# A change to a kernel

A Trainium2 kernel in raw Bass. Each change is traced through the code before it is run; then its result is given, and at the end why.

## The inputs

From the reference program:

~~~python
kernel_name = 'mk_macaron_d1_jaxref_r8_05fe4f'
~~~

The reference program's inputs, by name, type and shape:

~~~text
L0_attn_x: float32 [8, 512, 128]
L0_attn_Wq: float32 [128, 128]
L0_attn_Wk: float32 [128, 64]
L0_attn_Wv: float32 [128, 64]
L0_attn_Wo: float32 [128, 128]
L0_attn_head_scales: float32 [8]
L0_attn_head_dirs: float32 [8, 3]
L0_ffn_gate_w: float32 [16, 128]
L0_ffn_w1: float32 [16, 128, 512]
L0_ffn_w2: float32 [16, 512, 128]
~~~

## The kernel

This version passes the check below. Parts that the changes do not touch are left out, as marked.

~~~python
from contextlib import ExitStack
import numpy as np
import concourse.bass as bass
from concourse import mybir
F32 = mybir.dt.float32
BF16 = mybir.dt.bfloat16
I32 = mybir.dt.int32
ALU = mybir.AluOpType
ACT = mybir.ActivationFunctionType
X = mybir.AxisListType.X
P = 128
B, T, D = 8, 512, 128
TOKENS = B * T
TILES = TOKENS // P
TB = T // P
H, KV, HD = 8, 4, 16
G = H // KV
SINKS = 4
E, FF = 16, 512
CAP = 320
# ... lines 21 to 23 left out
FC = FF // P
ROW = D + 4
MEAN, RSTD, WEIGHT, TOKEN = D, D + 1, D + 2, D + 3
NOWHERE = 8000.0
EPS = 1e-5
SCALE = 0.25
MASKED = -1e30
# ... lines 31 to 33 left out
KR = NP * HD
MR = KV * 3
# ... lines 36 to 39 left out
    def add(name, a):
        a = np.ascontiguousarray(a, np.float32).reshape(P, -1)
        tabs[name] = a
        cols[name] = a.shape[1]
# ... lines 44 to 65 left out
    own = np.where(p[None, :] <= q[:, None], 0.0, MASKED)
# ... lines 67 to 89 left out
        self.sem, self.base, self.local, self.turn = sem, 0, 0, None
    def enter(self, turn, per):
        self.base, self.local, self.turn, self.per = self.value(), 0, turn, per
    def leave(self, turns):
        assert self.local == self.per, (self.sem, self.local, self.per)
        self.base, self.local, self.turn = self.base + turns * self.per, 0, None
# ... lines 96 to 101 left out
class Bank:
    def __init__(self):
        self.last = None
    def take(self, eng, i, sem, reads, wait=lambda eng, s, value: eng.wait_ge(s, value)):
        if self.last is not None:
            s, value, at = self.last
            v = value(at if isinstance(at, int) == isinstance(i, int) else i - 1)
            if not isinstance(v, int) or v > 0:
                wait(eng, s, v)
        self.last = (sem, reads, i)
    def drain(self, eng, i):
        s, value, at = self.last
        eng.wait_ge(s, value(at if isinstance(at, int) else i - 1))
def macaron(nc, x, Wq, Wk, Wv, Wo, head_scales, head_dirs, gate_w, w1, w2, out):
# ... lines 116 to 131 left out
    with ctx:
        def sb(name, shape, dt=F32):
            return ctx.enter_context(nc.sbuf_tensor(name, shape, dt))
        def sem(name):
            return ctx.enter_context(nc.semaphore(name))
        cft = sb("cft", [P, cf.shape[1]])
        cht = sb("cht", [P, ch.shape[1]], BF16)
        tab = {k: cft[:, a:b] for k, (a, b) in at.items()}
        tab16 = {k: cht[:, a:b] for k, (a, b) in ath.items()}
        ident, identb = tab["ident"], tab16["identb"]
# ... lines 142 to 147 left out
        gwT = sb("gwT", [P, E])
# ... lines 149 to 153 left out
        stats = sb("stats", [P, TB, 6])
        mv = [sb(f"mv{i}", [P, TB, 2]) for i in range(2)]
        veps = sb("veps", [P, TB])
        rstd = [sb(f"rstd{i}", [P, TB]) for i in range(2)]
        nbias = sb("nbias", [P, TB])
        xn = sb("xn", [P, TB, D])
        xnT = sb("xnT", [P, TB, P])
        lmax = sb("lmax", [P, TB])
        ldiff = sb("ldiff", [P, TB, E])
        lexp = sb("lexp", [P, TB, E])
        lsum = sb("lsum", [P, TB])
        cand = sb("cand", [P, TB, E])
        first = sb("first", [P, TB])
        onehot = sb("onehot", [P, TB, E], BF16)
        place = sb("place", [P, TB, E])
        base = sb("base", [P, E])
        slot = sb("slot", [P, TB])
        limit = sb("limit", [P, TB])
        valid = sb("valid", [P, TB])
        tok_now = sb("tok_now", [P, TB])
        slot_i = [sb(f"slot_i{i}", [P, TB], I32) for i in range(2)]
        pay = [sb(f"pay{i}", [P, TB, ROW]) for i in range(2)]
# ... lines 176 to 213 left out
        pskT = sb("pskT", [H * SINKS, P])
        vsink = sb("vsink", [H * SINKS, G, P])
        probs = [sb(f"probs{i}", [P, KV, 2, G, P]) for i in range(2)]
        ou = sb("ou", [P, G, P])
        rden = sb("rden", [P, G, KV])
        on = sb("on", [P, D])
        oT = sb("oT", [P, P])
        sc = [ctx.enter_context(nc.psum_tensor(f"sc{i}", [P, 2, 512], F32)) for i in range(2)]
        b4, b5, b6, b7 = (ctx.enter_context(nc.psum_tensor(f"b{i}", [P, 512], F32)) for i in (4, 5, 6, 7))
# ... lines 223 to 242 left out
        r_var = sem("r_var")
        r_rstd = sem("r_rstd")
        r_shift = sem("r_shift")
        r_xn = sem("r_xn")
        r_turned = sem("r_turned")
        r_xnT = sem("r_xnT")
        r_logits = sem("r_logits")
        r_diff = sem("r_diff")
        r_exp = sem("r_exp")
        r_onehot = sem("r_onehot")
        r_rank = sem("r_rank")
        r_based = sem("r_based")
        r_slots = sem("r_slots")
        r_payx = sem("r_payx")
        scattered = [sem("scattered0"), sem("scattered1")]
# ... lines 258 to 293 left out
        ps_turned = sem("ps_turned")
        ps_copied = sem("ps_copied")
        st_ready = sem("st_ready")
        st_exp = sem("st_exp")
        pv_ready = sem("pv_ready")
        u_copied = sem("u_copied")
        u_turned = sem("u_turned")
        o_normed = sem("o_normed")
        o_turned = sem("o_turned")
        o_copied = sem("o_copied")
        wo_ready = sem("wo_ready")
        x_added = sem("x_added")
        N_WEIGHTS = 7
        ST = TB - 1
        def wait(eng, s, value):
            if not isinstance(value, int) or value > 0:
                eng.wait_ge(s, value)
        def wait_apart(eng, s, value):
            if isinstance(value, int):
                return wait(eng, s, value)
            value = eng.to_reg(value)
            eng.wait_ge(tables_in, 48)
            eng.wait_ge(s, value)
        def has(i, n):
            return not isinstance(i, int) or 0 <= i < n
# ... lines 319 to 337 left out
            for c, per in counts:
                c.leave((hi - lo) // 2)
            for i in range(hi, stop):
                step(i, i // 2, i % 2)
# ... lines 342 to 349 stand in the diff
            half, h = HD // 2, H + KV
            two = slice(2 * u, 2 * u + 2)
            v.tensor_tensor(roped[:, two], qkv[:, two], cos4[:, two].unsqueeze(2).to_broadcast([P, 2, h, HD]), ALU.mult)
            v.tensor_tensor(rtmp[:, two, :, 0:half], qkv[:, two, :, half:], sin4[:, two, 0:half].unsqueeze(2).to_broadcast([P, 2, h, half]), ALU.mult)
            link(v.tensor_tensor(rtmp[:, two, :, half:], qkv[:, two, :, 0:half], sin4[:, two, half:].unsqueeze(2).to_broadcast([P, 2, h, half]), ALU.mult))
            v.tensor_tensor(roped[:, two], roped[:, two], rtmp[:, two], ALU.add).then_inc(a_roped, 1)
        block = ctx.enter_context(nc.Block())
        @block.sync
        def _(sp):
# ... lines 359 to 361 left out
            sp.dma_start(cht[:, :], ch_d).then_inc(tables_in, 16)
# ... lines 363 to 374 left out
            sp.dma_start(wqkv[:, 0:D], Wq).then_inc(weights_in, 16)
            sp.dma_start(wqkv[:, D:D + KV * HD], Wk).then_inc(weights_in, 16)
            sp.dma_start(wqkv[:, D + KV * HD:2 * D], Wv).then_inc(weights_in, 16)
# ... lines 378 to 416 left out
            for b in range(B):
                wait(sp, x1_in, 16 * b)
# ... lines 419 to 421 left out
            for b in range(B):
                sp.wait_ge(x_added, TB * (b + 1))
                sp.dma_start(out_b[b], xall[:, TB * b:TB * (b + 1), :]).then_inc(out_written, 16)
            experts(1)
            for u in range(2):
                sp.wait_ge(e_scattered[u], 16 * PC * PAIRS)
        @block.tensor
# ... lines 429 to 465 stand in the diff
            def experts(phase):
                g0 = PAIRS * phase
                def turn_in(p):
                    g = p + g0
                    wait(pe, e_rows, (max(g - 2, g0) if isinstance(p, int) else g - 2) * PC)
                    for c in range(PC):
                        pe.wait_ge(e_xn, g * PC + (c + 1))
                        last = turn(b4[:, P * c:P * (c + 1)] if c < 4 else b5[:, 0:P], en[:, c, :], ident)
                    last.then_inc(e_turned, 1)
                def up(p, a):
# ... lines 476 to 479 left out
                    for f in range(FC):
                        wait(pe, e_gelu, (g * 2 + a - 1) * FC + f + 1)
                        mm(hid[f], w1s[a][:, P * f:P * (f + 1)], enT[:, :, HALF * a:HALF * (a + 1)],
                           start=True, stop=True).then_inc(e_hid, 1)
                def down(p, a):
                    g = p + g0
                    pe.wait_ge(w2_in[a], (g + 1) * 16)
                    wait(pe, e_yT[a], g)
                    for f in range(FC):
                        pe.wait_ge(e_gelu, (g * 2 + a) * FC + f + 1)
                        last = mm(yps[a], w2s[a][:, f, :], hT[a][:, f, :], start=(f == 0), stop=(f == FC - 1))
                    last.then_inc(e_yps[a], 1)
                def turn_back(p):
# ... lines 493 to 499 left out
                    for c in range(PC):
                        last = turn(b4[:, P * c:P * (c + 1)] if c < 4 else b5[:, 0:P], yT[:, c, :], ident)
# ... lines 502 to 535 left out
            def a_turn(bb, b):
                bank6.take(pe, b, a_xnT, lambda b: b + 4)
                for t in range(TB):
                    pe.wait_ge(a_xn, bb * TB + (t + 1))
                    last = turn(b6[:, P * t:P * (t + 1)], an[:, t, :], ident)
                last.then_inc(a_turned, 1)
            def a_project(bb, b, half):
                pe.wait_ge(a_xnT, bb + 1)
                bank6.take(pe, b, a_qkv_copied, lambda b: (b + 2) * 2 + half + 1)
                for u in range(2):
                    last = mm(b6[:, 2 * D * u:2 * D * (u + 1)], anT[:, 2 * half + u, :], wqkv[:, :],
                              start=(u == 0), stop=(u == 1), skip_group_check=True)
                last.then_inc(a_qkv, 1)
            def turn_q(n, t, bb, b, d):
                pe.wait_ge(a_stacked, bb * 2 + (t // 2 + 1))
                bank4.take(pe, b, q_copied, lambda b: b * TB + d + 1)
                for h in range(H):
                    last = turn(b4h[0:KR, P * h:P * (h + 1)], qs[:, t, h, :], identb)
                last.then_inc(q_turned, 1)
            def turn_k(n, t, b, d):
                bank4.take(pe, b, k_copied, lambda b: b * TB + d + 1)
                for j in range(KV):
                    last = turn(b4h[0:KR, P * j:P * (j + 1)], ks[:, t, j, :], identb)
                last.then_inc(k_turned, 1)
            def scores(n, t):
                pe.wait_ge(k_copied, n + 1)
                lo = 0 if t else P
                for h in range(2):
                    wait(pe, st_exp, n * 2 + h - 3)
                    for jj in range(2):
                        j = 2 * h + jj
                        bank = sc[h][:, jj, :].rearrange("p (g k) -> p g k", g=G)
                        for g in range(G):
                            last = mm(bank[:, g, lo:2 * P], qT[0:KR, j, g, t, :],
# ... lines 570 to 572 left out
            def sink_scores(t, b):
# ... lines 574 to 577 left out
                for h in range(H):
                    last = mm(cols[:, h, :], qT[0:KR, h // G, h % G, t, :], kT[0:KR, h // G, 0, 0:SINKS],
                              start=(t > 1 and h == 0), stop=(h == H - 1), skip_group_check=True)
                last.then_inc(sink_ready, 1)
            def turned_scores(n, t, h, more):
# ... lines 583 to 585 left out
                for jj in range(2):
                    j = 2 * h + jj
                    bank = sc[h][:, jj, :].rearrange("p (b g q) -> p b g q", b=2, g=G)
# ... lines 589 to 591 left out
                    for kb in range(lo, 2):
                        last = mm(bank[:, kb], kT[:, j, t - 1 + kb, :], qT[:, j, :, t, :], start=False, stop=(kb == 1), skip_group_check=True)
                last.then_inc(st_ready, 1)
            def turn_max(n, b, d):
                pe.wait_ge(nm_split, n + 1)
                bank6.take(pe, b, nm_copied, lambda b: b * TB + d + 1)
                for g in range(G):
                    last = turn(b6h[KR:KR + MR, P * g:P * (g + 1)], nm3[:, g].rearrange("p k c -> p (k c)"), identb)
                last.then_inc(nm_turned, 1)
            def turn_sinks(t, bb, b):
                pe.wait_ge(ps_exp, bb * ST + t)
                bank6.take(pe, b, ps_copied, lambda b: b * ST + t if t < ST else b * ST)
                turn(b6[0:H * SINKS, 0:P], psk[t % 2][:, :], ident).then_inc(ps_turned, 1)
# ... lines 605 to 609 left out
            def values(n, t, h, bb):
                if h == 0:
                    pe.wait_ge(v_copied, n + 1)
                    wait(pe, u_copied, n)
                pe.wait_ge(st_exp, n * 2 + h + 1)
                first = 0 if t else 1
                for kb in range(first, 2):
                    for j in (2 * h, 2 * h + 1):
                        last = mm(b5[2 * HD * j:2 * HD * (j + 1), 0:G * P], vaug[:, t - 1 + kb, j, :],
                                  probs[t % 2][:, j, kb].rearrange("p g q -> p (g q)"),
                                  start=(kb == first), stop=(t == 0 and kb == 1), skip_group_check=True)
                if h == 1:
                    if t:
                        pe.wait_ge(ps_copied, bb * ST + t)
                        pe.wait_ge(a_vsink, bb + 1)
                        for g in range(G):
                            last = mm(b5[:, P * g:P * (g + 1)], vsink[:, g, :], pskT[:, :], start=False, stop=(g == G - 1), skip_group_check=True)
                    last.then_inc(pv_ready, 1)
            def turn_sums(n, b, d):
                pe.wait_ge(u_copied, n + 1)
                bank6.take(pe, b, o_normed, lambda b: b * TB + d + 1)
                for g in range(G):
                    last = turn(b6[:, P * g:P * (g + 1)], ou[:, g, :], ident)
                last.then_inc(u_turned, 1)
            def turn_out(n, b, d):
                pe.wait_ge(o_normed, n + 1)
                bank4.take(pe, b, o_copied, lambda b: b * TB + d + 1)
                turn(b4[:, 0:P], on[:, :], ident).then_inc(o_turned, 1)
            def project(n, b, d):
                pe.wait_ge(o_copied, n + 1)
                bank7.take(pe, b, x_added, lambda b: b * TB + d + 1)
                mm(b7[:, 0:D], oT[:, :], wo[:, :], start=True, stop=True).then_inc(wo_ready, 1)
            def step(b):
                for t in range(TB):
                    k = b * TB + t
                    c, d, e, f = k + 1, k + 2, k - 1, k - 2
                    tc, td, te = (t + 1) % TB, (t + 2) % TB, (t - 1) % TB
# ... lines 647 to 657 left out
                    if has(f, TILES):
                        turn_sums(f, b, t - 2)
                    if has(k, TILES):
                        turned_scores(k, t, 0, has(c, TILES))
                    if has(e, TILES):
                        values(e, te, 0, be)
                    if has(d, TILES):
                        turn_k(d, td, b, t + 2)
                    if has(k, TILES):
# ... lines 667 to 674 stand in the diff
                        turn_out(f, b, t - 2)
# ... lines 676 to 682 stand in the diff
                        a_project(b + 2, b, t)
                        if t == 1 and isinstance(b, int) and b == -2:
                            warm(5)
                    if t == 3 and has(b + 3, B):
# ... lines 687 to 694 stand in the diff
            bank6.drain(pe, 0)
            bank7.drain(pe, 0)
            experts(1)
        @block.scalar
        def _(act):
            act.wait_ge(gw_turned, 1)
            nc.scalar.copy(gwT[:, :], b6[:, 0:E]).then_inc(gw_copied, 1)
            def normalise(n0, dst, r, nb, done, which=range(TB)):
                for t in which:
# ... lines 704 to 718 stand in the diff
                    normalise((k + 1) * TB, xn, rstd[(u + 1) % 2], nbias, r_xn)
                    r_copy(k + 1)
                if has(k, B):
                    r_exps(k)
                    wait_apart(act, x_in[u], j * 16 + 16)
                    wait_apart(act, scattered[u], j * (16 * TB))
                    nc.scalar.copy(pay[u][:, :, 0:D], tiles(k * TB, TB)).then_inc(r_payx, 1)
            sweep2(act, route_step, -1, R_LO, R_HI, B)
            def experts(phase):
                g0 = PAIRS * phase
                nc.scalar.activation(ready[:, phase:phase + 1], tab["ident"][:, 0:1], ACT.Gelu_apprx_tanh)
                def gelus(p, a):
                    g = p + g0
                    wait(act, e_yps[a], g)
# ... lines 733 to 735 left out
                def y_copy(p, a):
                    g = p + g0
                    act.wait_ge(e_yps[a], g + 1)
                    wait(act, e_back, g)
                    nc.scalar.copy(yT[:, :, HALF * a:HALF * (a + 1)], yps[a].rearrange("p (c q) -> p c q", c=PC)).then_inc(e_yT[a], 1)
# ... lines 741 to 750 left out
            nc.scalar.activation(ready[:, 2:3], tab["ident"][:, 0:1], ACT.Exp)
# ... lines 752 to 754 left out
            def qkv_copy(bb, half):
                act.wait_ge(a_qkv, bb * 2 + half + 1)
                wait(act, a_roped, bb * 2)
                ps = b6[:, :].rearrange("p (u h d) -> p u h d", u=2, d=HD)
# ... lines 759 to 777 stand in the diff
                                       b4h[0:KR, :].rearrange("r (h q) -> r h q", h=H)).then_inc(q_copied, 1)
                    for h in range(2):
                        if has(k, TILES):
                            act.wait_ge(st_ready, k * 2 + h + 1)
                            wait(act, pv_ready, k - 1)
                            if t:
                                nc.scalar.activation(probs[t % 2][:, 2 * h:2 * h + 2].rearrange("p j b g q -> p j (b g q)"),
                                                     sc[h][:], ACT.Exp).then_inc(st_exp, 1)
                            else:
                                nc.scalar.activation(probs[0][:, 2 * h:2 * h + 2, 1].rearrange("p j g q -> p j (g q)"),
                                                     sc[h][:, :, G * P:2 * G * P], ACT.Exp).then_inc(st_exp, 1)
                        if h == 0 and t == 2 and has(b + 3, B) and has(k, TILES):
                            a_norm_wait(b + 3)
                            normalise((b + 3) * TB, an, arstd, anbias, a_xn, (0, 1))
                        if h == 0 and t == 3 and has(b - 1, B):
                            r_norm_wait(b - 1 + B)
                            normalise((b - 1) * TB, xn, rstd[0], nbias, r_xn, (0, 1))
                        if h == 0 and has(d, TILES):
# ... lines 796 to 804 stand in the diff
                        else:
                            a_norm_wait(b + 3)
                            normalise((b + 3) * TB, an, arstd, anbias, a_xn)
                    if t == 3 and has(b - 1, B):
                        normalise((b - 1) * TB, xn, rstd[0], nbias, r_xn, (2, 3))
                    if has(c, TILES):
                        act.wait_ge(nm_turned, c + 1)
                        nc.scalar.copy(qT[KR:KR + MR, :, :, tc, :].rearrange("r k g q -> r g k q"),
                                       b6h[KR:KR + MR, 0:G * P].rearrange("r (g q) -> r g q", g=G).unsqueeze(2).to_broadcast([MR, G, KV, P])).then_inc(nm_copied, 1)
                        if tc:
                            act.wait_ge(ps_diff, b * ST + tc)
                            wait(act, ps_turned, b * ST + tc - 2)
                            nc.scalar.activation(psk[tc % 2][:, :], psd[:].rearrange("p h s -> p (h s)"), ACT.Exp).then_inc(ps_exp, 1)
                    if t < 2 and has(b + 2, B):
                        qkv_copy(b + 2, t)
                    if t == 3 and has(b - 1, B):
                        r_copy(b - 1 + B)
                    if t == 3 and has(b + 3, B):
                        act.wait_ge(a_turned, b + 4)
# ... lines 824 to 834 stand in the diff
            v = nc.vector
            chain = Count(vec_chain)
            def link(ins, wait=wait):
                ins.then_inc(vec_chain, 1)
                wait(dve, vec_chain, chain.up())
            def mark(ins):
                ins.then_inc(vec_chain, 1)
                return chain.up()
            def need(value):
                wait(dve, vec_chain, value)
            dve.wait_ge(tables_in, 48)
# ... lines 846 to 902 stand in the diff
                if has(k, B):
                    r_route(k, u, j * (16 * TB), b5)
                if has(k + 2, B):
                    dve.wait_ge(x_in[u], j * 16 + 32)
                    means((k + 2) * TB, stats, mv[u], veps, r_var)
                if has(k, B):
                    r_place(k, u)
            fresh_ranks()
            sweep2(dve, route_step, -2, R_LO, R_HI, B, [(chain, 2 * ROUTE_LINKS)])
            def experts(phase):
                g0 = PAIRS * phase
                def norm(p):
                    g = p + g0
                    dve.wait_ge(rows_in, (g + 1) * 16)
                    wait(dve, e_turned, g)
                    for c in range(PC):
                        r = rows[:, bass.ds(p, 1), c, :].rearrange("p a w -> p (a w)")
                        v.tensor_scalar(en[:, c, :], r[:, 0:D], r[:, MEAN:MEAN + 1], r[:, RSTD:RSTD + 1], ALU.subtract, ALU.mult).then_inc(e_xn, 1)
                def copy_in(p):
                    g = p + g0
                    dve.wait_ge(e_turned, g + 1)
                    wait(dve, e_hid, g * (2 * FC))
                    v.tensor_copy(enT[:, 0:4, :].rearrange("p c q -> p (c q)"), b4[:, :])
                    v.tensor_copy(enT[:, 4, :], b5[:, 0:P]).then_inc(e_xT, 1)
                def add_back(p, u, before):
                    g = p + g0
                    wait(dve, e_scattered[u], before * (16 * PC))
# ... lines 930 to 975 left out
            def bend(bb):
# ... lines 977 to 985 left out
                v.tensor_tensor(rest[:], roped[:], part1[:], ALU.subtract).then_inc(a_bent, 1)
            q5 = qs[:].rearrange("p t h (s d) -> p t h s d", s=NP)
            k5 = ks[:].rearrange("p t h (s d) -> p t h s d", s=NP)
            def stack(bb, half):
# ... lines 990 to 992 left out
                wait(dve, k_turned, (bb - 1) * TB + 2 * half + 2)
# ... lines 994 to 996 left out
                for t in (2 * half, 2 * half + 1):
# ... lines 998 to 1000 left out
                    ins = v.tensor_copy(k5[:, t, :, 0:5:4, :], part2[:, t, H:].unsqueeze(2).to_broadcast([P, KV, 2, HD]))
                ins.then_inc(a_stacked, 1)
            def add(n):
                dve.wait_ge(wo_ready, n + 1)
                xf = tiles(n, 1).rearrange("p a d -> p (a d)")
                v.tensor_tensor(xf, b7[:, 0:D], xf, ALU.add).then_inc(x_added, 1)
            def output(n):
                dve.wait_ge(u_turned, n + 1)
                o5 = b6[:, 0:G * P].rearrange("p (g j u d) -> p g j u d", g=G, u=2, d=HD)
                link(v.reciprocal(rden[:], o5[:, :, :, 1, 0]))
# ... lines 1011 to 1016 stand in the diff
                    c, f = k + 1, k - 2
                    if t == 1 and has(b, B):
                        dve.wait_ge(a_vs, b + 1)
                        wait(dve, pv_ready, b * TB)
                        v.tensor_tensor(vsink[:], b7[0:H * SINKS, 0:P].unsqueeze(1).to_broadcast([H * SINKS, G, P]),
                                        tab["own_head"][0:H * SINKS, :].rearrange("p (g c) -> p g c", g=G), ALU.mult).then_inc(a_vsink, 1)
                    if t == 2 and has(b + 3, B):
                        dve.wait_ge(a_rstd, b + 4)
                        shift(amv, arstd, anbias, a_shift)
                    if has(c, TILES):
# ... lines 1027 to 1034 stand in the diff
                        if has(b - 2, B):
                            r_route(b - 2 + B, b % 2, 16 * TB * (4 + (b - 2) // 2), b7, (mv[0], rstd[0]))
                    if t == 1:
                        if has(b + 3, B):
                            dve.wait_ge(x1_in, (b + 4) * 16)
                            wait(dve, a_xn, (b + 3) * TB)
                            means((b + 3) * TB, astats, amv, aveps, a_var)
# ... lines 1042 to 1048 stand in the diff
                            dve.wait_ge(r_xn, (b - 1 + B) * TB)
                            means((b - 1) * TB, stats, mv[0], veps, r_var)
                    if t == 3:
                        if has(b - 1, B):
                            r_shift_of(b - 1 + B, 0)
                        if isinstance(b, int) and b == -2:
                            dve.wait_ge(a_qkv_copied, 2)
                            rotate(v, link, 1)
                        if has(b + 2, B):
# ... lines 1058 to 1065 stand in the diff
            gp = nc.gpsimd
            chain = Count(pool_chain)
            def link(ins):
                ins.then_inc(pool_chain, 1)
                pool.wait_ge(pool_chain, chain.up())
            gp.memset(vaug[:, :, :, HD:2 * HD], 1.0)
            pool.wait_ge(tables_in, 48)
            def rstds(g, ve, r, var, done):
                pool.wait_ge(var, g + 1)
                gp.tensor_tensor(r[:, :], ve[:, :], tab["nhalf"], ALU.pow).then_inc(done, 1)
            def scatter(g, s, phase, which=range(TB)):
                wait_apart(pool, r_slots, g + 1)
                wait_apart(pool, r_payx, g + 1)
                for t in which:
                    gp.indirect_dma_start(out=slots_d[phase], out_offset=bass.IndirectOffsetOnAxis(ap=slot_i[s][:, t:t + 1], axis=0),
                                          in_=pay[s][:, t, :], in_offset=None, bounds_check=E * CAP - 1, oob_is_err=False).then_inc(scattered[s], 16)
# ... lines 1082 to 1100 left out
            def rope(bb):
                wait(pool, a_bent, bb)
                for u in range(1 if isinstance(bb, int) and bb == 0 else 2):
                    pool.wait_ge(a_qkv_copied, bb * 2 + u + 1)
                    rotate(gp, link, u)
            def step(b):
                for t in range(TB):
                    k = b * TB + t
                    d = k + 2
                    if has(d, TILES):
                        pool.wait_ge(a_qkv_copied, (b + (t + 2) // TB) * 2 + 2)
                        wait(pool, pv_ready, k)
                        gp.tensor_copy(vaug[:, (t + 2) % TB, :, 0:HD], vall[:, bass.ds(d, 1)].rearrange("p a k d -> p (a k) d")).then_inc(v_copied, 1)
                    if t == 1 and has(b + 3, B):
# ... lines 1115 to 1132 stand in the diff
_INS = ["L0_attn_x", "L0_attn_Wq", "L0_attn_Wk", "L0_attn_Wv", "L0_attn_Wo", "L0_attn_head_scales", "L0_attn_head_dirs",
        "L0_ffn_gate_w", "L0_ffn_w1", "L0_ffn_w2"]
def kernel(**inputs):
    import numpy as _np
    import concourse.bacc as _bacc
# ... lines 1138 to 1149 left out
~~~

## The check

Each version is built for the chip and then run in the instruction-level simulator with its race detector on. The run must end, and the outputs must be finite and agree with the reference within bounds. A version can fail by a data race, a semaphore race, a deadlock, NaN or inf, wrong values, a read of memory that it has not written, or a refusal by the build. The simulator fills memory that was never written with NaN and refuses most reads of bytes that still belong to an earlier tile. The race detector takes semaphore waits and drains, with what follows from them, as order. Queue order serves between TensorE's matmuls and transposes, except in the row-tile case below; on another engine it does not order a compute instruction's write after an earlier compute instruction's read, whatever the distance. It also counts as data races, when nothing orders them, two engines on one PSUM bank and 32-partition quadrant, reads included; two matmuls from different row tiles of one tiling mode into one bank and quadrant; and two Pool instructions in which different Q7 cores both read or both write the same 16 partitions, the cores being counted from each operand's start partition. A wait on an engine's compute instruction covers its earlier compute instructions. Most reads of SBUF or PSUM bytes last written under another tensor's name are refused, padding included.

## Change 1, to the kernel above

~~~diff
--- before.py
+++ after.py
@@ -342,8 +342,10 @@
         R_LO, R_HI = 2, B - 2
         E_LO, E_HI = 1, PAIRS - 1
         E2_LO, E2_HI = 2, PAIRS - 2
-        def last_batch(b):
-            return isinstance(b, int) and b == B
+        HALVES = (range(0, TB // 2), range(TB // 2, TB))
+        LAST = 2 * B - 1
+        def scattered_of(b):
+            return scattered[b % 2], 16 * TB * (4 + b // 2)
         def tiles(n, k):
             return xall[:, bass.ds(n, k), :]
         def rotate(v, link, u):
@@ -429,37 +431,38 @@
         def _(pe):
             mm, turn = nc.tensor.matmul, nc.tensor.transpose
             bank4, bank5, bank6, bank7 = Bank(), Bank(), Bank(), Bank()
-            def warm(n):
+            def warm(n, into=sc[1][:, 1, :]):
                 for _ in range(n):
-                    mm(sc[1][:, 1, :], identb, cht[:, 0:512], start=True, stop=True)
+                    mm(into, identb, cht[:, 0:512], start=True, stop=True)
             pe.wait_ge(tables_in, 48)
             bank6.take(pe, 0, gw_copied, lambda i: 1)
             turn(b6[:, 0:E], gw[:, :], ident[0:E, 0:E]).then_inc(gw_turned, 1)
-            def r_turn(g, i, g_of):
-                bank4.take(pe, i, r_xnT, lambda i: g_of(i) + 1)
-                for t in range(TB):
-                    pe.wait_ge(r_xn, g * TB + (t + 1))
-                    last = turn(b4[:, P * t:P * (t + 1)], xn[:, t, :], ident)
+            def r_turn(g, i, g_of, bank, ps, normed, ts=range(TB)):
+                bank.take(pe, i, r_xnT, lambda i: g_of(i) + 1)
+                for t in ts:
+                    pe.wait_ge(r_xn, normed + (t + 1))
+                    last = turn(ps[:, P * t:P * (t + 1)], xn[:, t, :], ident)
                 last.then_inc(r_turned, 1)
-            def r_logit(g, i, g_of, bank, ps):
+            def r_logit(g, i, g_of, bank, ps, ts=range(TB)):
                 pe.wait_ge(r_xnT, g + 1)
                 bank.take(pe, i, r_diff, lambda i: g_of(i) + 1)
-                for t in range(TB):
-                    last = mm(ps[:, E * t:E * (t + 1)], xnT[:, t, :], gwT[:, :], start=(t == 0), stop=(t == TB - 1), skip_group_check=True)
+                for t in ts:
+                    last = mm(ps[:, E * t:E * (t + 1)], xnT[:, t, :], gwT[:, :], start=(t == ts[0]), stop=(t == ts[-1]), skip_group_check=True)
                 last.then_inc(r_logits, 1)
-            def r_ranks(g, i, g_of):
+            def r_ranks(g, i, g_of, bank, ps, ts=range(TB)):
+                n = len(ts)
                 pe.wait_ge(r_onehot, g + 1)
-                bank7.take(pe, i, r_based, lambda i: g_of(i) + 1)
-                mm(b7[:, 0:TB * E], tab16["upto"], onehot[:].rearrange("p t e -> p (t e)"), start=True, stop=False, skip_group_check=True)
-                for t in range(TB):
-                    last = mm(b7[:, E * (t + 1):E * (TB + 1)].rearrange("p (t e) -> p t e", e=E), tab16["ones"],
-                              onehot[:, t:t + 1, :].to_broadcast([P, TB - t, E]), start=False, stop=(t == TB - 1), skip_group_check=True)
+                bank.take(pe, i, r_based, lambda i: g_of(i) + 1)
+                mm(ps[:, 0:n * E], tab16["upto"], onehot[:, ts[0]:ts[0] + n].rearrange("p t e -> p (t e)"), start=True, stop=False, skip_group_check=True)
+                for t in range(n):
+                    last = mm(ps[:, E * (t + 1):E * (n + 1)].rearrange("p (t e) -> p t e", e=E), tab16["ones"],
+                              onehot[:, ts[0] + t:ts[0] + t + 1, :].to_broadcast([P, n - t, E]), start=False, stop=(t == n - 1), skip_group_check=True)
                 last.then_inc(r_rank, 1)
             def route_step(k, j, u):
                 if has(k + 1, B):
-                    r_turn(k + 1, k, lambda i: i + 1)
+                    r_turn(k + 1, k, lambda i: i + 1, bank4, b4, (k + 1) * TB)
                 if has(k, B):
-                    r_ranks(k, k, lambda i: i)
+                    r_ranks(k, k, lambda i: i, bank7, b7)
                 if has(k + 1, B):
                     r_logit(k + 1, k, lambda i: i + 1, bank5, b5)
             sweep2(pe, route_step, -1, R_LO, R_HI, B)
@@ -667,8 +670,8 @@
                         turned_scores(k, t, 1, has(c, TILES))
                     if t == 0 and has(b - 2, B):
                         r_logit(b - 2 + B, b, lambda i: i - 2 + B, bank7, b7)
-                    if t == (1 if last_batch(b) else 2) and has(b - 2, B):
-                        r_ranks(b - 2 + B, b, lambda i: i - 2 + B)
+                    if t == 2 and has(b - 2, B):
+                        r_ranks(b - 2 + B, b, lambda i: i - 2 + B, bank7, b7)
                     if has(c, TILES):
                         turn_max(c, b, t + 1)
                     if has(f, TILES):
@@ -676,7 +679,7 @@
                     if has(e, TILES):
                         values(e, te, 1, be)
                     if t == 3 and has(b - 1, B):
-                        r_turn(b - 1 + B, b, lambda i: i - 1 + B)
+                        r_turn(b - 1 + B, b, lambda i: i - 1 + B, bank4, b4, (b - 1 + B) * TB)
                     if has(f, TILES):
                         project(f, b, t - 2)
                     if t < 2 and has(b + 2, B):
@@ -687,8 +690,32 @@
                         a_turn(b + 3, b)
                         if isinstance(b, int) and b < -1:
                             warm(2 if b == -3 else 5)
-            for b in range(-3, B + 2):
+            def closing():
+                full, late = LAST - 1, (LAST, LAST + 1)
+                turn_sinks(ST, B - 1, B)
+                r_logit(full, B, lambda i: full, bank7, b7)
+                turn_sums(TILES - 2, B, -2)
+                for h in range(2):
+                    values(TILES - 1, TB - 1, h, B - 1)
+                turned, logits, ranks = sc[1][:, 0, :], sc[0][:, 0, :], sc[0][:, 1, :]
+                bank_t, bank_l, bank_r = Bank(), Bank(), Bank()
+                r_ranks(full, B, lambda i: full, bank_r, ranks)
+                turn_out(TILES - 2, B, -2)
+                r_turn(late[0], B, lambda i: late[0], bank_t, turned, LAST * TB, HALVES[0])
+                project(TILES - 2, B, -2)
+                turn_sums(TILES - 1, B, -1)
+                r_logit(late[0], B, lambda i: late[0], bank_l, logits, HALVES[0])
+                turn_out(TILES - 1, B, -1)
+                project(TILES - 1, B, -1)
+                r_ranks(late[0], B, lambda i: late[0], bank_r, ranks, HALVES[0])
+                warm(6, b5[:, :])
+                r_turn(late[1], B, lambda i: late[1], bank_t, turned, LAST * TB, HALVES[1])
+                warm(2, b5[:, :])
+                r_logit(late[1], B, lambda i: late[1], bank_l, logits, HALVES[1])
+                r_ranks(late[1], B, lambda i: late[1], bank_r, ranks, HALVES[1])
+            for b in range(-3, B):
                 step(b)
+            closing()
             pe.wait_ge(st_exp, 2 * TILES)
             pe.wait_ge(u_copied, TILES)
             bank4.drain(pe, 0)
@@ -704,15 +731,19 @@
                     nc.scalar.activation(dst[:, t, :], tiles(n0 + t, 1).rearrange("p a d -> p (a d)"), ACT.Identity,
                                          scale=r[:, t:t + 1], bias=nb[:, t:t + 1]).then_inc(done, 1)
             def r_norm_wait(g):
-                wait_apart(act, r_turned, g)
+                wait_apart(act, r_turned, min(g, LAST))
                 wait_apart(act, r_shift, g + 1)
-            def r_copy(g):
+            def r_copy(g, ps=b4, ts=range(TB)):
                 act.wait_ge(r_turned, g + 1)
-                wait(act, r_logits, g)
-                nc.scalar.copy(xnT[:].rearrange("p t c -> p (t c)"), b4[:, :]).then_inc(r_xnT, 1)
-            def r_exps(g):
+                wait(act, r_logits, min(g, LAST))
+                nc.scalar.copy(xnT[:, ts[0]:ts[-1] + 1].rearrange("p t c -> p (t c)"), ps[:, P * ts[0]:P * (ts[-1] + 1)]).then_inc(r_xnT, 1)
+            def r_exps(g, ts=range(TB)):
                 act.wait_ge(r_diff, g + 1)
-                nc.scalar.activation(lexp[:].rearrange("p t e -> p (t e)"), ldiff[:].rearrange("p t e -> p (t e)"), ACT.Exp).then_inc(r_exp, 1)
+                some = slice(ts[0], ts[-1] + 1)
+                nc.scalar.activation(lexp[:, some].rearrange("p t e -> p (t e)"), ldiff[:, some].rearrange("p t e -> p (t e)"), ACT.Exp).then_inc(r_exp, 1)
+            def r_pay(b, ts=range(TB)):
+                act.wait_ge(*scattered_of(b))
+                nc.scalar.copy(pay[b % 2][:, ts[0]:ts[-1] + 1, 0:D], tiles(b * TB + ts[0], len(ts))).then_inc(r_payx, 1)
             def route_step(k, j, u):
                 if has(k + 1, B):
                     r_norm_wait(k + 1)
@@ -759,19 +790,27 @@
                 nc.scalar.copy(qkv[:, 2 * half:2 * half + 2], ps[:, :, 0:H + KV])
                 nc.scalar.copy(vall[:, bass.ds(bb * TB + 2 * half, 2)].rearrange("p u k d -> p u (k d)"),
                                b6[:, :].rearrange("p (u c) -> p u c", u=2)[:, :, D + KV * HD:]).then_inc(a_qkv_copied, 1)
+            def sums_copy(f):
+                act.wait_ge(pv_ready, f + 1)
+                wait(act, u_turned, f)
+                nc.scalar.copy(ou[:].rearrange("p g q -> p (g q)"), b5[:, 0:G * P]).then_inc(u_copied, 1)
+            def sinks_copy(e, turned):
+                act.wait_ge(ps_turned, turned)
+                wait(act, pv_ready, e)
+                nc.scalar.copy(pskT[:, :], b6[0:H * SINKS, 0:P]).then_inc(ps_copied, 1)
+            def out_copy(f):
+                act.wait_ge(o_turned, f + 1)
+                wait(act, wo_ready, f)
+                nc.scalar.copy(oT[:, :], b4[:, 0:P]).then_inc(o_copied, 1)
             def step(b):
                 for t in range(TB):
                     k = b * TB + t
                     c, d, e, f = k + 1, k + 2, k - 1, k - 2
                     tc, td, te = (t + 1) % TB, (t + 2) % TB, (t - 1) % TB
                     if has(f, TILES):
-                        act.wait_ge(pv_ready, f + 1)
-                        wait(act, u_turned, f)
-                        nc.scalar.copy(ou[:].rearrange("p g q -> p (g q)"), b5[:, 0:G * P]).then_inc(u_copied, 1)
+                        sums_copy(f)
                     if has(e, TILES) and te:
-                        act.wait_ge(ps_turned, (b + (t - 1) // TB) * ST + te)
-                        wait(act, pv_ready, e)
-                        nc.scalar.copy(pskT[:, :], b6[0:H * SINKS, 0:P]).then_inc(ps_copied, 1)
+                        sinks_copy(e, (b + (t - 1) // TB) * ST + te)
                     if has(d, TILES):
                         act.wait_ge(q_turned, d + 1)
                         nc.scalar.copy(qT[0:KR, :, :, td, :].rearrange("r k g q -> r (k g) q"),
@@ -796,9 +835,7 @@
                             act.wait_ge(k_turned, d + 1)
                             nc.scalar.copy(kT[0:KR, :, td, :], b4h[0:KR, 0:KV * P].rearrange("r (k q) -> r k q", k=KV)).then_inc(k_copied, 1)
                     if has(f, TILES):
-                        act.wait_ge(o_turned, f + 1)
-                        wait(act, wo_ready, f)
-                        nc.scalar.copy(oT[:, :], b4[:, 0:P]).then_inc(o_copied, 1)
+                        out_copy(f)
                     if t == 2 and has(b + 3, B):
                         if has(k, TILES):
                             normalise((b + 3) * TB, an, arstd, anbias, a_xn, (2, 3))
@@ -824,11 +861,30 @@
                         wait(act, a_qkv, (b + 3) * 2)
                         nc.scalar.copy(anT[:].rearrange("p t c -> p (t c)"), b6[:, :]).then_inc(a_xnT, 1)
                     if t == 0 and has(b - 2, B):
-                        act.wait_ge(scattered[b % 2], 16 * TB * (4 + (b - 2) // 2))
-                        nc.scalar.copy(pay[b % 2][:, :, 0:D], tiles((b - 2) * TB, TB)).then_inc(r_payx, 1)
+                        r_pay(b - 2)
                         r_exps(b - 2 + B)
-            for b in range(-3, B + 2):
+            def closing():
+                turned = sc[1][:, 0, :]
+                sums_copy(TILES - 2)
+                sinks_copy(TILES - 1, B * ST)
+                r_exps(LAST - 1)
+                r_pay(B - 2)
+                r_norm_wait(LAST)
+                normalise((B - 1) * TB, xn, rstd[0], nbias, r_xn, HALVES[0])
+                out_copy(TILES - 2)
+                r_copy(LAST, turned, HALVES[0])
+                sums_copy(TILES - 1)
+                out_copy(TILES - 1)
+                r_exps(LAST, HALVES[0])
+                r_pay(B - 1, HALVES[0])
+                r_norm_wait(LAST + 1)
+                normalise((B - 1) * TB, xn, rstd[0], nbias, r_xn, HALVES[1])
+                r_copy(LAST + 1, turned, HALVES[1])
+                r_exps(LAST + 1, HALVES[1])
+                r_pay(B - 1, HALVES[1])
+            for b in range(-3, B):
                 step(b)
+            closing()
             experts(1)
         @block.vector
         def _(dve):
@@ -846,57 +902,61 @@
             def fresh_ranks():
                 v.tensor_copy(base[:, :], tab["base"])
                 link(v.tensor_copy(tok_now[:, :], tab["token"]))
-            def means(n0, st, m, ve, done):
-                for t in range(TB):
+            def means(n0, st, m, ve, done, ts=range(TB)):
+                some = slice(ts[0], ts[-1] + 1)
+                for t in ts:
                     ins = v.bn_stats(st[:, t, :], tiles(n0 + t, 1).rearrange("p a d -> p (a d)"))
                 link(ins, wait_apart)
-                for t in range(TB):
+                for t in ts:
                     ins = v.bn_aggr(m[:, t, :], st[:, t, :])
                 link(ins)
-                v.tensor_scalar(ve[:, :], m[:, :, 1], EPS, None, ALU.add).then_inc(done, 1)
-            def shift(m, r, nb, done):
-                v.scalar_tensor_tensor(nb[:, :], m[:, :, 0], -1.0, r[:, :], ALU.mult, ALU.mult).then_inc(done, 1)
-            def r_shift_of(g, s):
+                v.tensor_scalar(ve[:, some], m[:, some, 1], EPS, None, ALU.add).then_inc(done, 1)
+            def shift(m, r, nb, done, ts=range(TB)):
+                some = slice(ts[0], ts[-1] + 1)
+                v.scalar_tensor_tensor(nb[:, some], m[:, some, 0], -1.0, r[:, some], ALU.mult, ALU.mult).then_inc(done, 1)
+            def r_shift_of(g, s, ts=range(TB)):
                 dve.wait_ge(r_rstd, g + 1)
-                wait(dve, r_xn, g * TB)
-                shift(mv[s], rstd[s], nbias, r_shift)
-            def r_route(g, s, before, ps, norm=None):
+                wait(dve, r_xn, min(g, LAST) * TB)
+                shift(mv[s], rstd[s], nbias, r_shift, ts)
+            def r_route(g, s, before, ps, norm=None, ts=range(TB)):
                 m, r = (mv[s], rstd[s]) if norm is None else norm
-                logits = ps[:, 0:TB * E].rearrange("p (t e) -> p t e", e=E)
+                n_ts, some = len(ts), slice(ts[0], ts[-1] + 1)
+                logits = ps[:, ts[0] * E:(ts[-1] + 1) * E].rearrange("p (t e) -> p t e", e=E)
                 dve.wait_ge(r_logits, g + 1)
-                largest = mark(v.tensor_reduce(lmax[:, :], logits, X, ALU.max))
+                largest = mark(v.tensor_reduce(lmax[:, some], logits, X, ALU.max))
                 need(largest)
-                v.tensor_tensor(ldiff[:], logits, lmax[:, :].unsqueeze(2).to_broadcast([P, TB, E]), ALU.subtract).then_inc(r_diff, 1)
+                v.tensor_tensor(ldiff[:, some], logits, lmax[:, some].unsqueeze(2).to_broadcast([P, n_ts, E]), ALU.subtract).then_inc(r_diff, 1)
                 dve.wait_ge(r_diff, g + 1)
-                candidates = mark(v.scalar_tensor_tensor(cand[:], ldiff[:], 0.0, tab["descend"].unsqueeze(1).to_broadcast([P, TB, E]), ALU.is_equal, ALU.mult))
+                candidates = mark(v.scalar_tensor_tensor(cand[:, some], ldiff[:, some], 0.0, tab["descend"].unsqueeze(1).to_broadcast([P, n_ts, E]), ALU.is_equal, ALU.mult))
                 need(candidates)
-                chosen = mark(v.tensor_reduce(first[:, :], cand[:], X, ALU.max))
+                chosen = mark(v.tensor_reduce(first[:, some], cand[:, some], X, ALU.max))
                 need(chosen)
-                v.tensor_tensor(onehot[:], cand[:], first[:, :].unsqueeze(2).to_broadcast([P, TB, E]), ALU.is_equal).then_inc(r_onehot, 1)
+                v.tensor_tensor(onehot[:, some], cand[:, some], first[:, some].unsqueeze(2).to_broadcast([P, n_ts, E]), ALU.is_equal).then_inc(r_onehot, 1)
                 wait(dve, scattered[s], before)
-                v.tensor_copy(pay[s][:, :, MEAN], m[:, :, 0])
-                v.tensor_copy(pay[s][:, :, RSTD], r[:, :])
-                v.tensor_copy(pay[s][:, :, TOKEN], tok_now[:, :])
-                v.tensor_scalar(tok_now[:, :], tok_now[:, :], float(T), None, ALU.add)
-            def r_place(g, s):
+                v.tensor_copy(pay[s][:, some, MEAN], m[:, some, 0])
+                v.tensor_copy(pay[s][:, some, RSTD], r[:, some])
+                v.tensor_copy(pay[s][:, some, TOKEN], tok_now[:, some])
+                v.tensor_scalar(tok_now[:, some], tok_now[:, some], float(T), None, ALU.add)
+            def r_place(g, s, ps=b7, ts=range(TB)):
+                n_ts, some = len(ts), slice(ts[0], ts[-1] + 1)
                 dve.wait_ge(r_exp, g + 1)
-                mark(v.tensor_reduce(lsum[:, :], lexp[:], X, ALU.add))
+                mark(v.tensor_reduce(lsum[:, some], lexp[:, some], X, ALU.add))
                 dve.wait_ge(r_rank, g + 1)
-                placed = mark(v.tensor_tensor(place[:], b7[:, 0:TB * E].rearrange("p (t e) -> p t e", e=E),
-                                              base[:, :].unsqueeze(1).to_broadcast([P, TB, E]), ALU.add))
-                v.tensor_scalar(limit[:, :], first[:, :], -float(CAP), float((E + 1) * CAP), ALU.mult, ALU.add)
+                placed = mark(v.tensor_tensor(place[:, some], ps[:, 0:n_ts * E].rearrange("p (t e) -> p t e", e=E),
+                                              base[:, :].unsqueeze(1).to_broadcast([P, n_ts, E]), ALU.add))
+                v.tensor_scalar(limit[:, some], first[:, some], -float(CAP), float((E + 1) * CAP), ALU.mult, ALU.add)
                 need(placed)
-                own = mark(v.tensor_tensor(place[:], place[:], onehot[:], ALU.mult))
-                v.tensor_tensor(base[:, :], b7[:, TB * E:(TB + 1) * E], base[:, :], ALU.add).then_inc(r_based, 1)
-                doubled = mark(v.tensor_scalar(lsum[:, :], lsum[:, :], 2.0, None, ALU.mult))
+                own = mark(v.tensor_tensor(place[:, some], place[:, some], onehot[:, some], ALU.mult))
+                v.tensor_tensor(base[:, :], ps[:, n_ts * E:(n_ts + 1) * E], base[:, :], ALU.add).then_inc(r_based, 1)
+                doubled = mark(v.tensor_scalar(lsum[:, some], lsum[:, some], 2.0, None, ALU.mult))
                 need(own)
-                slotted = mark(v.tensor_reduce(slot[:, :], place[:], X, ALU.add))
+                slotted = mark(v.tensor_reduce(slot[:, some], place[:, some], X, ALU.add))
                 need(doubled)
-                v.reciprocal(pay[s][:, :, WEIGHT], lsum[:, :])
+                v.reciprocal(pay[s][:, some, WEIGHT], lsum[:, some])
                 need(slotted)
-                link(v.tensor_tensor(valid[:, :], slot[:, :], limit[:, :], ALU.is_lt))
-                link(v.scalar_tensor_tensor(slot[:, :], slot[:, :], NOWHERE, valid[:, :], ALU.subtract, ALU.mult))
-                v.tensor_scalar(slot_i[s][:, :], slot[:, :], NOWHERE, None, ALU.add).then_inc(r_slots, 1)
+                link(v.tensor_tensor(valid[:, some], slot[:, some], limit[:, some], ALU.is_lt))
+                link(v.scalar_tensor_tensor(slot[:, some], slot[:, some], NOWHERE, valid[:, some], ALU.subtract, ALU.mult))
+                v.tensor_scalar(slot_i[s][:, some], slot[:, some], NOWHERE, None, ALU.add).then_inc(r_slots, 1)
             def route_step(k, j, u):
                 if has(k + 1, B):
                     r_shift_of(k + 1, (u + 1) % 2)
@@ -1011,6 +1071,10 @@
                 wait(dve, o_turned, n)
                 v.tensor_tensor(on[:, :].rearrange("p (j g d) -> p g j d", g=G, d=HD), o5[:, :, :, 0],
                                 rden[:].unsqueeze(3).to_broadcast([P, G, KV, HD]), ALU.mult).then_inc(o_normed, 1)
+            def r_means_half(h):
+                dve.wait_ge(x_added, (B - 1) * TB + HALVES[h][-1] + 1)
+                dve.wait_ge(r_xn, LAST * TB)
+                means((B - 1) * TB, stats, mv[0], veps, r_var, HALVES[h])
             def step(b):
                 for t in range(TB):
                     k = b * TB + t
@@ -1027,8 +1091,6 @@
                         maxima(c, (t + 1) % TB, b)
                     if has(f, TILES):
                         output(f)
-                    if t == 1 and last_batch(b):
-                        r_place(b - 2 + B, b % 2)
                     if t == 0:
                         if has(b + 1, B):
                             stack(b + 1, 0)
@@ -1042,7 +1104,7 @@
                         if has(b + 1, B):
                             stack(b + 1, 1)
                     if t == 2:
-                        if has(b - 2, B) and not last_batch(b):
+                        if has(b - 2, B):
                             r_place(b - 2 + B, b % 2)
                         if has(b - 1, B):
                             dve.wait_ge(x_added, b * TB)
@@ -1058,8 +1120,26 @@
                             bend(b + 2)
                     if has(f, TILES):
                         add(f)
-            for b in range(-3, B + 2):
+                if b == B - 1:
+                    r_means_half(0)
+            def closing():
+                logits, ranks = sc[0][:, 0, :], sc[0][:, 1, :]
+                r_route(LAST - 1, (B - 2) % 2, scattered_of(B - 2)[1], b7, (mv[0], rstd[0]))
+                r_shift_of(LAST, 0, HALVES[0])
+                output(TILES - 2)
+                r_place(LAST - 1, (B - 2) % 2, ranks)
+                add(TILES - 2)
+                output(TILES - 1)
+                r_route(LAST, (B - 1) % 2, scattered_of(B - 1)[1], logits, (mv[0], rstd[0]), ts=HALVES[0])
+                add(TILES - 1)
+                r_means_half(1)
+                r_place(LAST, (B - 1) % 2, ranks, HALVES[0])
+                r_shift_of(LAST + 1, 0, HALVES[1])
+                r_route(LAST + 1, (B - 1) % 2, scattered_of(B - 1)[1], logits, (mv[0], rstd[0]), ts=HALVES[1])
+                r_place(LAST + 1, (B - 1) % 2, ranks, HALVES[1])
+            for b in range(-3, B):
                 step(b)
+            closing()
             experts(1)
         @block.gpsimd
         def _(pool):
@@ -1115,18 +1195,28 @@
                         rstds(b + 3, aveps, arstd, a_var, a_rstd)
                     if t == 1 and has(b + 2, B):
                         rope(b + 2)
-                    if t < 3 and 0 <= b - 3 < B - 2:
+                    if t < 3 and 0 <= b - 3:
                         scatter(b - 3 + B, (b - 1) % 2, 1, (t + 1,))
-                    if t == 2 and last_batch(b):
-                        scatter(b - 2 + B, 0, 1, (0,))
                     if t == 2 and has(b - 1, B):
                         rstds(b - 1 + B, veps, rstd[0], r_var, r_rstd)
                     if t == 3 and isinstance(b, int) and b == 1:
                         pool.wait_ge(fresh_out[1], 16 * PAIRS)
                     if t == 3 and has(b - 2, B):
-                        scatter(b - 2 + B, b % 2, 1, (0,) if b < B else (1, 2, 3) if last_batch(b) else range(TB))
-            for b in range(-3, B + 2):
+                        scatter(b - 2 + B, b % 2, 1, (0,) if b < B - 1 else range(TB))
+            def rstds_of_half(h):
+                ts = HALVES[h]
+                pool.wait_ge(r_var, LAST + h + 1)
+                gp.tensor_tensor(rstd[0][:, ts[0]:ts[-1] + 1], veps[:, ts[0]:ts[-1] + 1], tab["nhalf"][:, ts[0]:ts[-1] + 1], ALU.pow).then_inc(r_rstd, 1)
+            def closing():
+                rstds_of_half(0)
+                scatter(LAST - 1, (B - 2) % 2, 1, (0, 1, 2))
+                rstds_of_half(1)
+                scatter(LAST - 1, (B - 2) % 2, 1, (3,))
+                for h in range(2):
+                    scatter(LAST + h, (B - 1) % 2, 1, HALVES[h])
+            for b in range(-3, B):
                 step(b)
+            closing()
             pool.wait_ge(out_written, 16 * B)
             experts(1)
 ROUTE_LINKS = 12
~~~

### Trace

1. The diff, hunk by hunk.
   - Setup: `last_batch` goes; `HALVES` = (0,1),(2,3), `LAST` = 15 and `scattered_of(b)` arrive.
   - TensorE helpers: `warm`, `r_turn`, `r_logit`, `r_ranks` gain a bank, a PSUM view and a list of tiles.
   - TensorE step: `r_ranks` always at t == 2, and the calls are re-spelled. The loop ends at b = 7, then `closing()` uses b7, b6, b5, b4, `sc[0]`, `sc[1]`.
   - ScalarE: `r_copy`, `r_exps`, `r_pay` take halves; `sums_copy`, `sinks_copy`, `out_copy` are factored out; `closing()`.
   - VectorE: `means`, `shift`, `r_route`, `r_place` take halves. `r_means_half` is new, called at the end of step 7 and in `closing()`.
   - Pool: the scatter schedule, `rstds_of_half` writing `rstd[0]`, and `closing()`.

2. Numbering of routing groups. In phase 1, batch b is group b + 8. In step 7 VectorE does `means((b - 1) * TB, stats, mv[0], veps, r_var)` for batch 6 (group 14) at t = 2 and `r_shift_of(14, 0)` at t = 3. TensorE turns group 14 at t = 3. Left for `closing()` are `r_route(14)`, `r_place(14)` and batch 7, as groups 15 (tiles 28, 29) and 16 (tiles 30, 31).

3. Can `closing()` on TensorE start? `turn_sinks(3, 7, 8)` waits `ps_exp` ≥ 24, and 8 batches of 3 give 24. The bank6 holder before it is `turn_sums(29)`, wanting `o_normed` ≥ 30, which `output(29)` gives in step 7. `r_logit(14)` takes bank7 after `project(29)`, wanting `x_added` ≥ 7·4+1+1 = 30, given by `add(29)`. Both are met by work placed before `closing()`.

4. Do the sinks and sums line up? ScalarE's `sinks_copy(31, B * ST)` waits `ps_turned` ≥ 24, the 24th increment being that `turn_sinks`. `values(31, 3, h, 7)` waits `ps_copied` ≥ 24. `turn_sums(30)` waits `u_copied` ≥ 31; ScalarE's first action `sums_copy(30)` waits `pv_ready` ≥ 31, met by `values(30)` in step 7. No cycle here.

5. Are the scores banks free for reuse without a `take` wait, since `bank_t`, `bank_l`, `bank_r` are fresh? `values(31, …, h=1)` waits `st_exp` ≥ 64, ScalarE's last read of `sc`, and precedes `r_ranks(14)` into `sc[0][:, 1, :]`. Later uses have holders: `r_based`, `r_xnT`, `r_diff`. The warm-ups write b5 after `project(31)`, whose `o_copied` ≥ 32 comes after ScalarE's `sums_copy(31)`. The bank reuse holds.

6. Do the half counts agree? `r_turn(15, …, HALVES[0])` waits `r_xn` ≥ 61, 62, and group 16 waits 63, 64; ScalarE normalises two tiles each time from 60. `r_norm_wait(16)` waits `r_turned` ≥ min(16, 15) = 15, enough because the second half of `xn` is disjoint from the first and was last read by group 14's turn. `r_shift_of(16)` waits `r_rstd` ≥ 17 and `r_xn` ≥ 60. These agree.

7. Now the early call: at the end of step 7, `if b == B - 1: r_means_half(0)`. It waits `x_added` ≥ 28 + 1 + 1 = 30 (just made by `add(29)`) and `r_xn` ≥ 60 (ScalarE has normalised group 14). Then `means(28, stats, mv[0], veps, r_var, HALVES[0])` writes `mv[0][:, 0, :]`, `mv[0][:, 1, :]` and `veps[:, 0:2]`, bringing `r_var` to 16. Pool's earlier read of `veps` for group 14 is closed by the `r_rstd` ≥ 15 wait in `r_shift_of(14)`.

8. Who still needs the old `mv[0]` and `rstd[0]`? The `r_xn` wait retires ScalarE's use of `rstd[0]` and `nbias`. The other reader is `r_route(LAST - 1, …, b7, (mv[0], rstd[0]))`, the first line of VectorE's `closing()`, hence after `r_means_half(0)`. With the default `ts` it runs `v.tensor_copy(pay[s][:, some, MEAN], m[:, some, 0])` and `v.tensor_copy(pay[s][:, some, RSTD], r[:, some])` over all four tiles. Before the change, `r_route(14)` ran at b = 8, t = 0, and the means of batch 7 at t = 2, the opposite order.
   So columns 0 and 1 of MEAN for batch 6 now carry the means of batch 7's tiles 28 and 29.

9. Is the RSTD copy ordered against Pool? Pool's first closing action is `rstds_of_half(0)`: `pool.wait_ge(r_var, LAST + h + 1)` = 16, then it writes `rstd[0][:, 0:2]`. `r_var` reaches 16 in `r_means_half(0)`, before `r_route(14)` begins, so the wait does not cover the read. Could the read be ordered after the write instead? `r_route(14)` waits `r_logits` ≥ 15, `r_diff` ≥ 15, `vec_chain`, and `scattered[0]` ≥ 16·4·(4+3) = 448. The logits stem from group 14's turn and `gwT`; the 448 scatter increments end with batch 4's scatters, queued on Pool before the power. None of them waits for `r_rstd` = 16. The first VectorE wait on that is `r_shift_of(15)`, the line after `r_route(14)`.
   VectorE's read of `rstd[0][:, 0:2]` and Pool's write of the same bytes therefore have no order either way. The Trainium skill's architecture overview states that engines run in parallel and synchronise only through semaphores, so nothing else supplies one.

10. Remaining places, briefly. `rstds_of_half(1)` writes columns 2:4 after `r_var` = 17, from `r_means_half(1)`, which VectorE issues after `r_route(14)` and later waits; that half of `rstd[0]` is safe. `r_place(14)` reads `ranks` in `sc[0][:, 1, :]` after `r_rank` ≥ 15, and `r_route(15)` reads a different bank, `sc[0][:, 0, :]`. ScalarE's `r_pay(6)` waits `scattered[0]` ≥ 448, matching VectorE. Partial free-dimension slices start at partition 0 and are legal operands.

11. Weighing. No deadlock appears in the checked waits. Two faults share one cause, the early `r_means_half(0)`: the unordered Pool write of `rstd[0][:, 0:2]` against VectorE's RSTD copy, and the wrong MEAN (and possibly RSTD) in batch 6's payload. The missing order exists on every schedule, and the detector meets it during the run, before outputs are compared. The forecast is a data race on `rstd[0]`; wrong values would follow if it were not reported.

Verdict before the run: it fails with a data race (chance of passing: 4 in 100).

### Result

The version failed with a data race.

~~~text
RaceCondition: Single-core race (core 0)
READ(rstd0) without proper synchronization with prior op WRITE(rstd0) which is Pool instruction #218, but this READ is only synchronized with Pool instructions through #213.
Prior Instruction I-9075 :  PL TensorTensor wait:S[r_var]>=16 out=[dt.float32@rstd0_set:[[4, 128], [1, 2]]] in=[dt.float32@veps_set:[[4, 128], [1, 2]], dt.float32@cft_set+292:[[584, 128], [1, 2]]] op=AluOpType.pow  update:S[r_rstd]++1
Current Instruction I-7867 : DVE TensorCopy out=[dt.float32@pay0_set+129:[[528, 128], [132, 4]]] in=[dt.float32@rstd0_set:[[4, 128], [1, 4]]] 
~~~

## Trying a fix

Step 9 found this fault. The write is `rstds_of_half(0)` (Pool #218, `S[r_var]>=16`, columns 0:2). The read is the four-column RSTD copy of `r_route(LAST - 1, ...)` into `pay0`, synchronised only through Pool #213. Moving `r_means_half(0)` behind that route also cures the MEAN overwrite of step 8.

~~~diff
--- before.py
+++ after.py
@@ -1121,9 +1121,8 @@
                     if has(f, TILES):
                         add(f)
-                if b == B - 1:
-                    r_means_half(0)
             def closing():
                 logits, ranks = sc[0][:, 0, :], sc[0][:, 1, :]
                 r_route(LAST - 1, (B - 2) % 2, scattered_of(B - 2)[1], b7, (mv[0], rstd[0]))
+                r_means_half(0)
                 r_shift_of(LAST, 0, HALVES[0])
                 output(TILES - 2)
~~~

The increment of `r_var` to 16 now comes after both payload copies, so Pool's power waits for them; the `link` after `bn_stats` also keeps `bn_aggr` behind the MEAN read. `r_route(14)` needs nothing from `r_rstd` 16, and `r_shift_of(15)` still follows the means, so no cycle appears and all counts stay. The remaining risk is a second fault in `closing()` or in left-out lines, hidden by this one. Chance of passing: 86 in 100.

The patched version passed the check.

The pass confirms that moving `r_means_half(0)` behind `r_route(LAST - 1, ...)` orders Pool's overwrite after the payload copies, with no deadlock and outputs within bounds; the patched version was not run on a chip. This cures the fault, MEAN included, and keeps the halves and `closing()`. It gives up the early start: the means of tiles 28 and 29 no longer run ahead of group 14's route. The printed lines also declare `mv[1]` and `rstd[1]`; giving these to batch 7's groups might have kept the early start.

## Why change 1 failed

The rule, from the stated check, is that only waits and drains, with what follows from them, order two engines here. In the original kernel `r_route(14)` ran at b = 8, t = 0, and batch 7's `means` at t = 2, so Pool's `r_var` wait covered the read.

The fault is real on a chip too: the Trainium skill's architecture overview says engines synchronise only through semaphores, and MEAN is overwritten in program order anyway (chip not run).

The trace in hindsight. The trace's forecast was right, and for the reported cause. Steps 8 and 9 decided it and hold: step 8 found the last reader of the old statistics behind their overwrite, and step 9 found no VectorE wait on the half's power until the line after the read. Step 1's summary is loose, since `warm` gains just a PSUM view and `r_logit`, which already had a bank and a view, just a list of tiles. The 448 recounts as 16·4·7, whose last increments come from batch 4's scatters.

Step 8's fault, MEAN columns 0 and 1 taken from tiles 28 and 29, was not judged by the failing run: the MEAN copy stands just before the reported RSTD copy, but the run ended before the outputs were compared. In the patched version both copies precede the new means. The pass also closes the doubts over bank reuse and half counts in steps 3 to 6 for the simulator. Step 3's bank holder and step 5's last reader of `sc` lean partly on left-out lines.

To carry over. When a change moves the next group's statistics ahead of the previous group's last reader in a shared buffer, list every reader that still needs the old contents and check that each overwrite is ordered after it. On the reader's own engine the overwrite must also come later in the program; on another engine it must wait for an increment that is ordered after the read.
